# A change to a kernel

A Trainium2 kernel in raw Bass. Each change is traced through the code before it is run; then its result is given, and at the end why.

## The inputs

From the reference program:

~~~python
kernel_name = 'mk_rec_standalone_d1_rec_r8_24cf80'
~~~

The reference program's inputs, by name, type and shape:

~~~text
r_target_item: int32 [256, 2]
r_hist_item: int32 [256, 200, 2]
r_neg_hist_item: int32 [256, 200, 2]
r_hist_valid_lens: int32 [256]
r_sparse_feature: int32 [256, 8]
L0_rec_dense_feature: float32 [256, 16]
L0_rec_emb: float32 [12500, 32]
L0_rec_gru_wih: float32 [192, 64]
L0_rec_gru_whh: float32 [192, 64]
L0_rec_gru_bih: float32 [192]
L0_rec_gru_bhh: float32 [192]
L0_rec_augru_wih: float32 [192, 64]
L0_rec_augru_whh: float32 [192, 64]
L0_rec_augru_bih: float32 [192]
L0_rec_augru_bhh: float32 [192]
L0_rec_att_w1: float32 [256, 64]
L0_rec_att_b1: float32 [64]
L0_rec_att_w2: float32 [64, 16]
L0_rec_att_b2: float32 [16]
L0_rec_att_w3: float32 [16, 1]
L0_rec_att_b3: float32 [1]
L0_rec_bn_gamma: float32 [336]
L0_rec_bn_beta: float32 [336]
L0_rec_dnn_w1: float32 [336, 256]
L0_rec_dnn_b1: float32 [256]
L0_rec_dnn_w2: float32 [256, 128]
L0_rec_dnn_b2: float32 [128]
L0_rec_out_w: float32 [128, 1]
L0_rec_out_b: float32 [1]
~~~

## The kernel

This version passes the check below. Parts that the changes do not touch are left out, as marked.

~~~python
from contextlib import ExitStack
import concourse.bass as bass
from concourse import mybir
F32 = mybir.dt.float32
BF16 = mybir.dt.bfloat16
I32 = mybir.dt.int32
U32 = mybir.dt.uint32
ALU = mybir.AluOpType
ACT = mybir.ActivationFunctionType
AX = mybir.AxisListType
B, T, E, V = 256, 200, 32, 12500
D = 2 * E
HALF = D
P = 128
NSP = 8
ND = 16
# ... lines 17 to 20 left out
UN = 8
BODIES = T // UN
# ... lines 23 to 29 stand in the diff
               att_w3, att_b3, bn_par, w1, b1, w2, b2, out_w, out_b, out):
    ctx = ExitStack()
    with ctx:
        def sb(name, shape, dt=F32):
            return ctx.enter_context(nc.sbuf_tensor(name, shape, dt))
        def bank(name):
            return ctx.enter_context(nc.psum_tensor(name, [P, 512], F32))
        def sem(name):
            return ctx.enter_context(nc.semaphore(name))
# ... lines 39 to 45 left out
        def early(shape, dt=F32, rows_=P):
            n = 1
            for k in shape:
                n *= k
            words = n if dt != BF16 else n // 2
            flat = hist_a[:, :, :].rearrange("p k d -> p (k d)")[0:rows_, spare[0]:spare[0] + words]
            spare[0] += words
            assert spare[0] <= (UN + 1 + T) * D
            flat = flat if dt == F32 else flat.bitcast(dt)
            return flat if len(shape) == 1 else flat.rearrange("p (a b) -> p a b", a=shape[0])
# ... lines 56 to 70 left out
        above = early([B])
# ... lines 72 to 74 left out
        ends_i = sb("ends_i", [1, 2], I32)
        ends_f = sb("ends_f", [1, 2])
# ... lines 77 to 90 stand in the diff
        ab2 = sb("ab2", [P, 1])
        aw3 = sb("aw3", [P, 8])
# ... lines 93 to 106 left out
        att_bc = sb("att_bc", [P, 2 * UN, 2 * D])
        r_t = sb("r_t", [P, 2 * D])
        z_t = sb("z_t", [P, 2 * D])
        az_t = sb("az_t", [P, 2 * D])
        m_t = sb("m_t", [P, 2 * D])
        n_t = sb("n_t", [P, 2 * D])
        v_t = sb("v_t", [P, 2 * D])
        keep_t = sb("keep_t", [P, 2 * D])
        state = sb("state", [P, 2, 2 * D])
# ... lines 116 to 136 left out
        bank_r = [bank(f"bank_r{q}") for q in range(2)]
        bank_z = [bank(f"bank_z{q}") for q in range(2)]
        bank_n = [bank(f"bank_n{q}") for q in range(2)]
        turn_bank = [bank_r[1], bank_z[1]]
        bank_1 = bank("bank_1")
        bank_2 = bank("bank_2")
        att_dram = nc.dram_tensor("att_dram", [2, 2, 2 * T + UN, D], F32, kind="Internal").ap()
        s_ints = sem("s_ints")
        s_weights = sem("s_weights")
        s_dnn = sem("s_dnn")
        s_consts = sem("s_consts")
# ... lines 148 to 159 left out
        s_filed = sem("s_filed")
        s_permt = sem("s_permt")
        s_permc = sem("s_permc")
        s_query = sem("s_query")
# ... lines 164 to 169 stand in the diff
        s_l1 = [sem(f"s_l1_{c}") for c in range(2)]
        s_l1q = [sem(f"s_l1q_{c}") for c in range(2)]
# ... lines 172 to 182 left out
        s_hist = sem("s_hist")
        s_stored = sem("s_stored")
# ... lines 185 to 187 left out
        s_feat = sem("s_feat")
        s_dt = sem("s_dt")
# ... lines 190 to 215 left out
        alone = Steps("alone")
        aug_a = Steps("aug_a")
        gru_b = Steps("gru_b")
        both = Steps("both")
        def cols(tile, pair, off=0, u=0):
            if not pair:
                return tile[:, off + u % 2 * D:off + (u % 2 + 1) * D]
            four = tile[:, off:off + 4 * D].rearrange("p (k d) -> p k d", d=D)
            return four[:, 0:4:3, :] if u % 2 == 0 else four[:, 1:3, :]
        def chain_cols(c, off, u):
            at = off + (u % 2 if c == 0 else 1 - u % 2) * D
            return slice(at, at + D)
        def own(tile, pair):
            return tile[:, :].rearrange("p (c d) -> p c d", d=D) if pair else tile[:, 0:D]
        def blocks(tile, first, n):
            flat = tile[:, :, :].rearrange("p k d -> p (k d)")
            return flat[:, bass.ds(limited(first * D, 0, flat.shape[1] - n * D), n * D)]
        def b_slot(top, u):
            return top - 1 - u
        def pair_of_states(c, base, u):
            return blocks(hist_a, base + (UN + 1 + u), 2) if c == 0 else blocks(slot_x, b_slot(base, u + 1), 2)
        def pair_of_inputs(c, base, u):
            return blocks(slot_x, base + u, 2) if c == 0 else blocks(slot_x, b_slot(base, u + 1), 2)
# ... lines 239 to 251 left out
        def _(sp):
            sp.dma_start(lrow_i, lens_row).then_inc(s_ints, 16)
# ... lines 254 to 260 stand in the diff
            sp.dma_start(ab2[:, :], att_b2).then_inc(s_weights, 16)
            sp.dma_start(aw3[:, :], att_w3).then_inc(s_weights, 16)
            sp.dma_start(ab3[:, :], att_b3).then_inc(s_weights, 16)
# ... lines 264 to 308 left out
            at = held(sp, "first_at", (n_b & 1) * UN, 0, UN)
            load_att(1, 0, at, s_bc_both)
            with sp.Fori(0, n_rest) as i:
                first_a = held(sp, "next_a", (n_b + i + 1) * UN, UN, 2 * T)
                first_b = held(sp, "next_b", (i + 1) * UN, UN, T)
                at = held(sp, "next_at", ((n_b + i + 1) & 1) * UN, 0, UN)
                sp.wait_ge(both.az_ok, i * UN + 1)
                sp.wait_ge(s_bc, n_b * 32 + 32)
# ... lines 317 to 324 left out
        def _(pool):
            nc.gpsimd.memset(ident[:, :], 0.0).then_inc(s_consts, 1)
# ... lines 327 to 332 stand in the diff
                           allow_small_or_imprecise_dtypes=True).then_inc(s_consts, 1)
            nc.gpsimd.iota(pos_rank[:, 0:P], pattern=[[1, P]], base=0, channel_multiplier=0,
                           allow_small_or_imprecise_dtypes=True).then_inc(s_consts, 1)
            nc.gpsimd.iota(pos_rank[:, P:B], pattern=[[-1, P]], base=B - 1, channel_multiplier=0,
                           allow_small_or_imprecise_dtypes=True).then_inc(s_consts, 1)
            nc.gpsimd.iota(slot_no[:, :], pattern=[[1, T]], base=0, channel_multiplier=0,
                           allow_small_or_imprecise_dtypes=True).then_inc(s_consts, 1)
# ... lines 340 to 386 left out
        def _(pe):
            mm = nc.tensor.matmul
            pe.wait_ge(s_perm, 1)
            for c in range(2):
                for k in range(2):
                    last = mm(bank_r[c][:, 0:IDX + MISC], perm[:, k, c * P:(c + 1) * P],
# ... lines 393 to 395 left out
            for k in range(2):
                last = mm(bank_z[0][0:1, k * P:(k + 1) * P], ends[:, k:k + 1], ident[:, :], start=True, stop=True)
            last.then_inc(s_sorted, 1)
            for c in range(2):
                for k in range(2):
                    last = nc.tensor.transpose(bank_n[c][:, k * P:(k + 1) * P], perm[:, k, c * P:(c + 1) * P],
                                               ident[:, :])
            last.then_inc(s_permt, 1)
            pe.wait_ge(s_dnn, 128)
            for k in range(2):
                last = mm(bank_2[0:ND, 256:512], dense_sb[:, k, :], perm[:, k, :], start=k == 0, stop=k == 1)
            last.then_inc(s_dt, 1)
            def turn(m, k, q):
                pe.wait_ge(s_pair[2 * k + q], m * 64 + 64)
                if q == 0 and not (isinstance(m, int) and m == 0):
                    pe.wait_ge(s_filed, m * 8 + (4 * k - 3))
# ... lines 412 to 431 stand in the diff
                pe.wait_ge(s_qh[c], m)
                pe.wait_ge(s_a1[c], m)
                to = bank_1[:, 0:P]
                mm(to, aw1[:, 1, :], states, start=True, stop=False)
                mm(to, aw1[:, 3, :], qh[:, p % 2, :, :], start=False, stop=True).then_inc(s_l1[c], 1)
            def att_layer2(c, p, m):
                pe.wait_ge(s_a1[c], m + 1)
                mm(bank_2[:, 0:P], aw2[:, p, :], att1[:, :], start=p == 0, stop=p == 3,
                   skip_group_check=True).then_inc(s_l2[c], 1)
            def att_layer3(c, body1):
# ... lines 442 to 447 stand in the diff
                for q in range(2):
                    turn(0, k, q)
            pe.wait_ge(s_filed, 5)
            seed_rz(0, GRU, 0, pair_of_inputs(0, 0, 0))
            seed_n(0, GRU, 0, pair_of_inputs(0, 0, 0))
            pe.wait_ge(s_target, 64)
            nc.tensor.transpose(bank_1[:, 0:P], target[:, :, :].rearrange("p c d -> p (c d)"),
                                ident[:, :]).then_inc(s_query, 1)
            pe.wait_ge(s_qcopy, 4)
            pe.wait_ge(s_feat, 1)
            for c in range(2):
                last = mm(bank_2[:, c * D:(c + 1) * D], aw1[:, 0, :], query[c][:, :], start=True, stop=True)
            last.then_inc(s_hq, 1)
            pe.wait_ge(s_hqs, 2)
            n_slots, n_more = bounds(pe)
            n_b = pe.snap(n_more + 1)
            def phase1(i, turning):
# ... lines 465 to 473 stand in the diff
                        turn(i + 1, u // 4, u // 2 % 2)
                    if u == 2:
                        att_layer3(0, i + 1)
                    m = i * 4 + (u // 2 + 1)
                    if u % 2 == 0:
                        att_layer1(0, pair_behind(0, base, base - UN, u), (u // 2 - 1) % 4, m)
# ... lines 480 to 485 left out
                    if u % 2 == 0:
                        if u == 2:
                            pe.wait_ge(s_filed, i * 8 + 9)
# ... lines 489 to 503 left out
            def att_turn(c, bank_):
                pe.wait_ge(s_prob[c], 1)
                flat = prob[:, :, :].rearrange("p s t -> p (s t)")
                for k in range(4):
                    n = min(P, 2 * T - k * P)
# ... lines 509 to 533 stand in the diff
                    att_layer1(0, pair_of_states(0, T - UN, UN - 2), 3, BODIES * 4 + 1)
                if u == 1:
                    att_layer2(0, 3, BODIES * 4 + 1)
                if u == 2:
                    att_layer3(0, BODIES + 1)
                if u == 4:
# ... lines 540 to 546 stand in the diff
                    att_layer1(1, pair_behind(1, first_top, None, u - 1), u // 2 - 1, u // 2)
                if u == 4:
# ... lines 549 to 553 left out
            with pe.Fori(0, n_more) as j:
                i = pe.snap(limited(j + 1, 1, BODIES - 1))
                base, ba = pe.snap(j * UN + UN), pe.snap(j * UN)
                top = pe.snap(limited(n_slots * UN - base, UN, 2 * T))
                for u in range(UN):
                    chain_step(aug_a, 0, AUG, u, ba + (u + 1))
                    if u % 2 == 0:
                        chain_seed(gru_b, 1, GRU, base + u, pair_of_inputs(1, top, u))
                    else:
# ... lines 563 to 575 stand in the diff
            first = pe.snap(sp_min(pe, "first_pair", done, T - UN))
            for u in range(UN):
                chain_step(aug_a, 0, AUG, u, ba + (u + 1))
# ... lines 579 to 586 left out
                if u == 0:
                    pe.wait_ge(gru_b.state_ok, n_b * UN + 1)
# ... lines 589 to 598 left out
                if u % 2 and u < UN - 1:
                    chain_seed(aug_a, 0, AUG, ba + (u + 1), pair_of_states(0, ba, u + 1))
            n_rest = pe.snap(sp_max(pe, BODIES - n_b, n_b))
            with pe.Fori(0, n_rest) as i:
                base = pe.snap(sp_min(pe, "pair", (n_b + i) * UN, T - UN))
                begun = pe.snap(i * UN)
                top = pe.snap(limited(n_slots * UN - begun, UN, 2 * T))
# ... lines 606 to 612 stand in the diff
                    h = state[:, u % 2, :]
                    add_state(cols(bank_n[q], True, 4 * D, u), gw[:, 9 + N_, :], h).then_inc(both.n_mm, 1)
                    add_state(cols(bank_z[q], True, 0, u), gw[:, 9 + Z_, :], h).then_inc(both.z_mm, 1)
                    if u % 2 == 0:
                        seed_all(1 - q, AUG, 0, pair_of_states(0, base, u + 2))
# ... lines 618 to 621 left out
            for c in range(2):
                for k in range(2):
                    last = nc.tensor.transpose(bank_1[:, (2 * c + k) * P:(2 * c + k + 1) * P],
                                               sparse[:, c, k * P:(k + 1) * P], ident[:, :])
            last.then_inc(s_spt, 1)
            pe.wait_ge(s_norm, 1)
            for m in range(2):
                for k, rows_ in enumerate((P, P, D + ND)):
                    last = mm(bank_r[m][:, 0:B], w1_sb[0:rows_, k, m * P:(m + 1) * P], fnorm[k][0:rows_, :],
# ... lines 631 to 645 left out
        def _(act):
            A = nc.scalar.activation
            def file_piece(m, k, n):
# ... lines 649 to 652 left out
                dst = slot_x[s * D:(s + 1) * D, bass.ds(m * UN + (4 * k + e), 2, step=2), :]
                A(dst, src, ACT.Copy).then_inc(s_filed, 1)
            def sig_r(s, bank_, u, pair, t1):
                act.wait_ge(s.r_mm, t1)
                A(own(r_t, pair), cols(bank_, pair, 0, u), ACT.Sigmoid).then_inc(s.r_ok, 1)
            def sig_z(s, bank_, u, pair, t1):
                act.wait_ge(s.z_mm, t1)
                A(own(z_t, pair), cols(bank_, pair, 0, u), ACT.Sigmoid).then_inc(s.z_ok, 1)
            def tanh(s, bank_, u, pair, t1):
                act.wait_ge(s.pre_ok, t1)
                A(own(n_t, pair), cols(bank_, pair, 0, u), ACT.Tanh).then_inc(s.n_ok, 1)
            def att_relu1(c, m):
                act.wait_ge(s_l1q[c], m)
                act.wait_ge(s_l2[c], m)
                A(att1[:, :], bank_1[:, 0:P], ACT.Relu).then_inc(s_a1[c], 1)
            def att_relu2(c, seen):
                act.wait_ge(s_l2[c], seen)
# ... lines 670 to 676 stand in the diff
                last = A(perm_t[:, c, :], bank_n[c][:, 0:B], ACT.Copy)
            last.then_inc(s_permc, 1)
            act.wait_ge(s_dt, 1)
            A(feat[2][D:D + ND, :], bank_2[0:ND, 256:512], ACT.Copy).then_inc(s_feat, 1)
# ... lines 681 to 689 left out
            n_b = act.snap(n_more + 1)
            def phase1(i, turning):
                base = act.snap(i * UN) if not isinstance(i, int) else i * UN
# ... lines 693 to 715 left out
            def exps(c):
                act.wait_ge(s_max[c], 1)
                for s in range(2):
                    last = A(prob[:, s, :], score[c][:, s, UN:], ACT.Exp, bias=smx[:, s:s + 1],
                             accum_out=ssum[:, s:s + 1])
                last.then_inc(s_exp[c], 1)
# ... lines 722 to 735 stand in the diff
                    att_relu2(0, BODIES * 4 + 2)
                if u == 3:
# ... lines 738 to 740 left out
            with act.Fori(0, n_more) as j:
                i = act.snap(limited(j + 1, 1, BODIES - 1))
                base, ba = act.snap(j * UN + UN), act.snap(j * UN)
# ... lines 744 to 750 left out
            ba = act.snap(limited(n_more * UN, UN, T - UN))
# ... lines 752 to 766 left out
            A(std[:, :], mv[:, :, 1], ACT.Sqrt).then_inc(s_std, 1)
            act.wait_ge(s_h1, 1)
            for m in range(2):
                A(h1[:, m, :], bank_r[m][:, 0:B], ACT.Relu, bias=b1_sb[:, m:m + 1]).then_inc(s_h1c, 1)
            act.wait_ge(s_h2, 1)
            A(h2[:, :], bank_z[0][:, 0:B], ACT.Relu, bias=b2_sb[:, :]).then_inc(s_h2c, 1)
        @block.vector
        def _(dve):
            v = nc.vector
            count = [0]
            def link(ins):
                count[0] += 1
# ... lines 779 to 785 stand in the diff
            link(v.tensor_scalar(key_col[:, 0:1], iota_p[:, :], 0.0, None, ALU.add))
            link(v.tensor_scalar(key_col[:, 1:2], iota_p[:, :], float(P), None, ALU.add))
            link(v.scalar_tensor_tensor(key_col[:, :], lcol_i[:, :], float(B), key_col[:, :], ALU.mult, ALU.add))
# ... lines 789 to 795 left out
            at = IDX + MISC - 1
# ... lines 797 to 819 left out
            n_b = dve.snap(n_more + 1)
# ... lines 821 to 823 left out
            for f in range(2):
                link(v.tensor_tensor(rows[:, f, 0:T], srt[:, 0, 0:IDX].rearrange("p (k f) -> p f k", f=2)[:, f, :],
                                     from_b[:, 0:T, f], ALU.subtract))
                link(v.tensor_tensor(rows[:, f, 0:T], rows[:, f, 0:T], keep_a, ALU.mult))
                link(v.tensor_tensor(slot_idx[:, 0:T, f], rows[:, f, 0:T], from_b[:, 0:T, f], ALU.add))
            v.memset(slot_idx[:, 2 * T:, :], 0)
# ... lines 830 to 856 stand in the diff
            v.memset(hist_a[:, UN + 1 + T:, :], 0.0)
            v.memset(qh[:, :, :, :], 0.0)
            v.memset(att1[:, :], 0.0)
            v.memset(att2[:, :], 0.0)
# ... lines 861 to 867 stand in the diff
                v.memset(v_t[:, k:k + 1], 0.0).then_inc(free, 1)
            v.memset(z_t[:, :], 0.0).then_inc(s_setup, 1)
            dve.wait_ge(s_hq, 1)
            for c in range(2):
                v.tensor_scalar(hq[c][:, :], bank_2[:, c * D:(c + 1) * D], ab1[:, :], None,
                                ALU.add).then_inc(s_hqs, 1)
            def sums(s, bank_, u, pair, t1):
                dve.wait_ge(s.r_ok, t1)
                dve.wait_ge(s.n_mm, t1)
                v.tensor_tensor(own(m_t, pair), cols(bank_, pair, 4 * D, u), own(r_t, pair),
                                ALU.mult).then_inc(s.mul_ok, 1)
                dve.wait_ge(s.mul_ok, t1)
                v.tensor_tensor(cols(bank_, pair, 0, u), own(m_t, pair), cols(bank_, pair, 0, u),
                                ALU.add).then_inc(s.pre_ok, 1)
# ... lines 882 to 892 stand in the diff
                dve.wait_ge(both.z_ok, t1)
                a = blocks(att_bc, flip * (UN * 2) + 2 * u, 2)
# ... lines 895 to 927 stand in the diff
                                ALU.mult).then_inc(s_qh[c], 1)
            def att_add_query(c, m):
                twice = hq[c][:, :].rearrange("p (o d) -> p o d", o=1).to_broadcast([P, 2, D])
                to = bank_1[:, 0:P].rearrange("p (o d) -> p o d", o=2)
                dve.wait_ge(s_l1[c], m)
                v.tensor_tensor(to, to, twice, ALU.add).then_inc(s_l1q[c], 1)
            def file_scores(c, i, body1):
                dve.wait_ge(s_l3[c], body1)
                src = bank_2[:, P:P + 8].rearrange("p (g s) -> p s g", s=2)
                for e in range(2):
                    at = e if c == 0 else 1 - e
                    to = limited(i * UN + at, 0, T + at)
                    last = v.tensor_copy(score[c][:, :, bass.ds(to, 4, step=2)], src[e * D:(e + 1) * D])
                last.then_inc(s_sc[c], 1)
            def masks(c):
                for s in range(2):
                    last = v.tensor_scalar(mask[:, s, :], slot_no[0:D, 0:T], len_f[:, c, s:s + 1], None, ALU.is_lt)
# ... lines 945 to 952 left out
            def normalise(c):
                dve.wait_ge(s_exp[c], 1)
                link(v.reciprocal(ssum[:, :], ssum[:, :]))
                for s in range(2):
                    last = v.scalar_tensor_tensor(prob[:, s, :], prob[:, s, :], ssum[:, s:s + 1], mask[:, s, :],
                                                  ALU.mult, ALU.mult)
                last.then_inc(s_prob[c], 1)
            def copy_turned(c, bank_):
# ... lines 961 to 963 left out
                v.tensor_copy(prob_t[0:left, 3, :], bank_[0:left, 3 * D:4 * D]).then_inc(s_ptc[c], 1)
            masks(0)
            def phase1(i):
                base = dve.snap(i * UN) if not isinstance(i, int) else i * UN
                for u in range(UN):
                    t1 = base + (u + 1)
                    sums(alone, bank_n[u // 2 % 2], u, False, t1)
# ... lines 971 to 977 stand in the diff
                        dve.wait_ge(s_hist, base + (u + 2))
                        att_query(0, pair_behind(0, base, None, u + 1), u // 2)
# ... lines 980 to 987 left out
            v.memset(state[:, 0, D:2 * D], 0.0).then_inc(gru_b.state_ok, 1)
            v.memset(state[:, 0, 0:D], 0.0).then_inc(aug_a.state_ok, 1)
            first_top = limited(n_slots * UN, T + UN, 2 * T)
            for u in range(UN):
                def between():
                    if u % 2 == 0:
                        dve.wait_ge(s_stored, u + 2)
# ... lines 995 to 1001 stand in the diff
                    file_scores(0, BODIES, BODIES + 1)
                    score_max(0)
# ... lines 1004 to 1009 left out
            with dve.Fori(0, n_more) as j:
                i = dve.snap(limited(j + 1, 1, BODIES - 1))
                base, ba = dve.snap(j * UN + UN), dve.snap(j * UN)
                top = dve.snap(limited(n_slots * UN - base, UN, 2 * T))
                flip = dve.snap(j & 1)
                dve.wait_ge(s_bc, i * 32)
                for u in range(UN):
                    def between():
                        if u % 2 == 0:
                            dve.wait_ge(s_stored, base + (u + 2))
                            att_query(1, pair_behind(1, top, top + UN, u), (u // 2 - 1) % 4)
                        else:
# ... lines 1022 to 1035 stand in the diff
                if u == 1:
                    att_add_query(1, n_b * 4)
                if u == 3:
                    file_scores(1, n_b, n_b)
# ... lines 1040 to 1044 left out
            dve.wait_ge(aug_a.state_ok, n_b * UN + 1)
            dve.wait_ge(s_bc, n_b * 32 + 32)
            link(v.memset(state[:, 0, D:2 * D], 0.0))
            v.tensor_copy(v_t[:, :], state[:, 0, :]).then_inc(both.v_ok, 1)
            v.memset(keep_t[:, :], 0.0).then_inc(both.keep_ok, 1)
            v.memset(m_t[:, :], 0.0).then_inc(both.state_ok, 1)
            n_rest = dve.snap(sp_max(dve, BODIES - n_b, n_b))
            with dve.Fori(0, n_rest) as i:
                begun = dve.snap(i * UN)
                flip = dve.snap((n_b + i) & 1)
# ... lines 1055 to 1102 left out
def kernel(**inputs):
# ... lines 1104 to 1109 left out
    two = lambda a: np.ascontiguousarray(a.reshape(2, P, -1).transpose(1, 0, 2))
    ints = np.concatenate([hist.reshape(B, -1), x["r_target_item"], x["r_sparse_feature"], lens[:, None],
                           hist[:, ::-1].reshape(B, -1)], axis=1)
    gate_w, gate_b = [], []
# ... lines 1114 to 1129 left out
    three = lambda a: np.ascontiguousarray(pad(a[order]).reshape(3, P, -1).transpose(1, 0, 2))
    arrays = {
        "lens_row": np.broadcast_to(lens[None, :], (P, B)),
        "lens_col": lens.reshape(2, P).T,
        "ints": two(ints),
# ... lines 1135 to 1141 stand in the diff
        "att_b2": np.concatenate([x["L0_rec_att_b2"]] * 8)[:, None],
        "att_w3": aw3,
        "att_b3": np.broadcast_to(x["L0_rec_att_b3"][None, :], (D, 1)),
        "bn_par": three(np.stack([x["L0_rec_bn_gamma"], x["L0_rec_bn_beta"]], axis=1)),
# ... lines 1146 to 1160 left out
~~~

## The check

Each version is built for the chip and then run in the instruction-level simulator with its race detector on. The run must end, and the outputs must be finite and agree with the reference within bounds. A version can fail by a data race, a semaphore race, a deadlock, NaN or inf, wrong values, a read of memory that it has not written, or a refusal by the build. The simulator fills memory that was never written with NaN and refuses most reads of bytes that still belong to an earlier tile.

## Change 1, to the kernel above

~~~diff
--- before.py
+++ after.py
@@ -23,7 +23,7 @@
 SLOTS = 2 * T
 MISC = 2 + NSP + 1
 IDX = 2 * T
-WARM = 2
+WARM = 1
 R_, Z_, N_ = 0, 1, 2
 GRU, AUG = 0, 1
 def build_dien(nc, lens_row, lens_col, ints, dense, emb, gate_w, gate_b, att_w1, att_b1, att_w2, att_b2,
@@ -77,14 +77,14 @@
         table_call = sb("table_call", [P, 1])
         past_stage = sb("past_stage", [P, 1])
         ident = sb("ident", [P, P])
-        ones_b = sb("ones_b", [P, P], BF16)
         gw = sb("gw", [P, 12, P])
-        minus_r = sb("minus_r", [P, P])
-        gb = early([12, P], rows_=3)
-        gbs = early([8, P], rows_=3)
-        gbr = early([8, P], rows_=3)
-        gb1 = early([8, P], BF16, rows_=3)
-        bias_w = sb("bias_w", [P, 8, P], BF16)
+        minus_r = sb("minus_r", [P, 2, P])
+        gb_col = sb("gb_col", [P, 12])
+        bias_col = sb("bias_col", [P, 8])
+        parts = early([3, 8])
+        part_b = early([8], BF16)
+        bias_t = sb("bias_t", [P, P], BF16)
+        pick = sb("pick", [P, 8, P], BF16)
         aw1 = sb("aw1", [P, 4, P])
         ab1 = sb("ab1", [P, 1])
         aw2 = sb("aw2", [P, 4, P])
@@ -164,6 +164,8 @@
         s_qcopy = sem("s_qcopy")
         s_hq = sem("s_hq")
         s_hqs = sem("s_hqs")
+        s_parts = sem("s_parts")
+        s_bt = sem("s_bt")
         s_setup = sem("s_setup")
         s_ztail = sem("s_ztail")
         s_qh = [sem(f"s_qh{c}") for c in range(2)]
@@ -254,7 +256,7 @@
             sp.dma_start(lcol_i[:, :], lens_col).then_inc(s_ints, 16)
             sp.dma_start(raw[:, :, :], ints).then_inc(s_ints, 16)
             sp.dma_start(gw[:, :, :], gate_w).then_inc(s_weights, 16)
-            sp.dma_start(gb[:, :, :], gate_b).then_inc(s_weights, 16)
+            sp.dma_start(gb_col[:, :], gate_b).then_inc(s_weights, 16)
             sp.dma_start(aw1[:, :, :], att_w1).then_inc(s_weights, 16)
             sp.dma_start(ab1[:, :], att_b1).then_inc(s_weights, 16)
             sp.dma_start(aw2[:, :, :], att_w2).then_inc(s_weights, 16)
@@ -327,6 +329,13 @@
             pool.wait_ge(s_consts, 1)
             nc.gpsimd.affine_select(out=ident[:, :], in_=ident[:, :], compare_op=ALU.not_equal, fill=1.0, base=0,
                                     pattern=[[-1, P]], channel_multiplier=1).then_inc(s_consts, 1)
+            nc.gpsimd.memset(pick[:, :, :], 0.0).then_inc(s_consts, 1)
+            pool.wait_ge(s_consts, 3)
+            for k in range(3):
+                nc.gpsimd.affine_select(out=pick[:, :, :], in_=pick[:, :, :], compare_op=ALU.not_equal, fill=1.0,
+                                        base=-8 * k, pattern=[[-1, 8], [0, P]],
+                                        channel_multiplier=1).then_inc(s_consts, 1)
+                pool.wait_ge(s_consts, 4 + k)
             nc.gpsimd.iota(iota_b, pattern=[[1, B]], base=0, channel_multiplier=0,
                            allow_small_or_imprecise_dtypes=True).then_inc(s_consts, 1)
             nc.gpsimd.iota(iota_p[:, :], pattern=[[1, 1]], base=0, channel_multiplier=1,
@@ -412,20 +421,25 @@
                 pair = fetched[:, 4 * k + 2 * q:4 * k + 2 * q + 2, :].rearrange("p k d -> p (k d)")
                 done = nc.tensor.transpose(turn_bank[k][:, P * q:P * (q + 1)], pair, ident[:, :])
                 done.then_inc(s_turned, 1)
+            def add_bias(dst, at, first, n):
+                mm(dst, bias_t[0:24, :], pick[0:24, first:first + n, :], start=at == 0, stop=True,
+                   skip_group_check=True)
             def seed(to, at, bias, w, x):
-                mm(to[:, at:at + P], bias_w[:, bias, :], ones_b[:, :], start=at == 0, stop=w is None,
-                   skip_group_check=True)
-                if w is not None:
-                    mm(to[:, at:at + P], gw[:, w, :], x, start=False, stop=True, skip_group_check=True)
+                add_bias(to[:, at:at + P], at, bias, 1)
+                mm(to[:, at:at + P], gw[:, w, :], x, start=False, stop=True, skip_group_check=True)
             def seed_rz(q, kind, at, x):
                 seed(bank_r[q], at, 4 * kind + R_, 6 * kind + R_, x)
                 seed(bank_z[q], at, 4 * kind + Z_, 6 * kind + Z_, x)
             def seed_n(q, kind, at, x):
-                seed(bank_n[q], at, 4 * kind + 2, 6 * kind + N_, x)
-                seed(bank_n[q], 4 * D + at, 4 * kind + 3, None, None)
+                two = bank_n[q][:, :].rearrange("p (o n) -> p o n", o=2)[:, :, at:at + P]
+                add_bias(two, at, 4 * kind + 2, 2)
+                mm(bank_n[q][:, at:at + P], gw[:, 6 * kind + N_, :], x, start=False, stop=True,
+                   skip_group_check=True)
             def seed_all(q, kind, at, x):
                 seed_rz(q, kind, at, x)
                 seed_n(q, kind, at, x)
+            def seed_plain(to, kind, g, x):
+                mm(to[:, 0:P], gw[:, 6 * kind + g, :], x, start=True, stop=True, skip_group_check=True)
             def add_state(dst, w, h):
                 return mm(dst, w, h, start=False, stop=True, skip_group_check=True)
             def att_layer1(c, states, p, m):
@@ -442,6 +456,12 @@
                 pe.wait_ge(s_a2[c], body1)
                 mm(bank_2[:, P:P + 8], att2[:, :], aw3[:, :], start=True, stop=True,
                    skip_group_check=True).then_inc(s_l3[c], 1)
+            def keep_clock(bank_, n):
+                for _ in range(n):
+                    mm(bank_[:, 0:2 * P], ident[:, :], gw[:, 0:2, :], start=True, stop=True, skip_group_check=True)
+            pe.wait_ge(s_parts, 1)
+            nc.tensor.transpose(bank_2[0:24, 0:P], parts.rearrange("p k g -> p (k g)"), ident[:, :]).then_inc(s_bt, 1)
+            keep_clock(bank_1, 8)
             pe.wait_ge(s_setup, 1)
             pe.wait_ge(s_permc, 1)
             for k in range(2):
@@ -465,9 +485,12 @@
                 base = pe.snap(i * UN) if not isinstance(i, int) else i * UN
                 for u in range(UN):
                     q, t1 = u // 2 % 2, base + (u + 1)
+                    pe.wait_ge(alone.keep_ok, t1)
+                    add_state(cols(bank_r[0], False, 0, u), minus_r[:, GRU, :], keep_t[:, 0:D])
+                    pe.wait_ge(alone.v_ok, t1)
+                    add_state(cols(bank_r[0], False, 0, u), gw[:, 3 + R_, :], v_t[:, 0:D]).then_inc(alone.r_mm, 1)
                     pe.wait_ge(alone.state_ok, t1)
                     h = state[:, u % 2, 0:D]
-                    add_state(cols(bank_r[0], False, 0, u), gw[:, 3 + R_, :], h).then_inc(alone.r_mm, 1)
                     add_state(cols(bank_n[q], False, 4 * D, u), gw[:, 3 + N_, :], h).then_inc(alone.n_mm, 1)
                     add_state(cols(bank_z[0], False, 0, u), gw[:, 3 + Z_, :], h).then_inc(alone.z_mm, 1)
                     if turning and u % 2:
@@ -509,25 +532,29 @@
                     last = nc.tensor.transpose(bank_[0:n, k * D:(k + 1) * D], flat[:, k * P:k * P + n],
                                                ident[0:D, 0:D])
                 last.then_inc(s_pt[c], 1)
-            def keep_clock(bank_, n):
-                w = bias_w[:, 0:4, :].rearrange("p g c -> p (g c)")
-                for _ in range(n):
-                    mm(bank_[:, :], ones_b[:, :], w, start=True, stop=True, skip_group_check=True)
             def chain_step(s, c, kind, u, t1):
                 pe.wait_ge(s.state_ok, t1)
                 h = state[:, u % 2, c * D:(c + 1) * D]
                 for to, off, g, done in ((bank_r, 0, R_, s.r_mm), (bank_n, 4 * D, N_, s.n_mm), (bank_z, 0, Z_, s.z_mm)):
                     add_state(to[c][:, chain_cols(c, off, u)], gw[:, 6 * kind + 3 + g, :], h).then_inc(done, 1)
             def chain_seed(s, c, kind, t1, x):
+                chain_seed_rz(s, c, kind, t1, x)
+                chain_seed_n(s, c, kind, t1, x)
+            def chain_seed_rz(s, c, kind, t1, x):
                 pe.wait_ge(s.r_ok, t1)
                 pe.wait_ge(s.z_ok, t1)
-                seed_rz(c, kind, 0, x)
+                seed_plain(bank_r[c], kind, R_, x)
+                seed_plain(bank_z[c], kind, Z_, x)
+            def chain_seed_n(s, c, kind, t1, x):
                 pe.wait_ge(s.n_ok, t1)
-                seed_n(c, kind, 0, x)
+                seed_plain(bank_n[c], kind, N_, x)
+            def chain_first(c, kind, x):
+                for g, to in ((R_, bank_r), (Z_, bank_z), (N_, bank_n)):
+                    seed_plain(to[c], kind, g, x)
             keep_clock(bank_n[0], WARM)
             pe.wait_ge(s_filed, n_slots * 8 + 1)
             first_top = limited(n_slots * UN, T + UN, 2 * T)
-            seed_all(1, GRU, 0, pair_of_inputs(1, first_top, 0))
+            chain_first(1, GRU, pair_of_inputs(1, first_top, 0))
             for u in range(UN):
                 chain_step(gru_b, 1, GRU, u, u + 1)
                 if u == 0:
@@ -540,7 +567,7 @@
                     att_turn(0, bank_r[0])
                 if u == 6:
                     pe.wait_ge(s_ptc[0], 1)
-                    seed_all(0, AUG, 0, pair_of_states(0, 0, 0))
+                    chain_first(0, AUG, pair_of_states(0, 0, 0))
                 if u < 6:
                     keep_clock(bank_n[0], WARM)
                 if u % 2 and u > 1:
@@ -563,13 +590,14 @@
                         if u == 3:
                             att_layer3(1, i)
                         att_layer1(1, pair_behind(1, top, top + UN, u - 1), (u // 2 - 1) % 4, i * 4 + u // 2)
+                        chain_seed_rz(aug_a, 0, AUG, ba + (u + 1), pair_of_states(0, ba, u + 1))
                     chain_step(gru_b, 1, GRU, u, base + (u + 1))
                     if u % 2 == 0:
                         if u == 4:
                             pe.wait_ge(s_sc[1], i)
                         att_layer2(1, (u // 2 - 2) % 4, j * 4 + (u // 2 + 3))
                     else:
-                        chain_seed(aug_a, 0, AUG, ba + (u + 1), pair_of_states(0, ba, u + 1))
+                        chain_seed_n(aug_a, 0, AUG, ba + (u + 1), pair_of_states(0, ba, u + 1))
             ba = pe.snap(limited(n_more * UN, UN, T - UN))
             done = pe.snap(limited(n_b * UN, UN, T))
             last_top = pe.snap(limited(n_slots * UN - ba, UN, 2 * T))
@@ -606,7 +634,7 @@
                 for u in range(UN):
                     q, t1 = 1 - u // 2 % 2, begun + (u + 1)
                     pe.wait_ge(both.keep_ok, t1)
-                    add_state(cols(bank_r[q], True, 0, u), minus_r[:, :], keep_t[:, :])
+                    add_state(cols(bank_r[q], True, 0, u), minus_r[:, AUG, :], keep_t[:, :])
                     pe.wait_ge(both.v_ok, t1)
                     add_state(cols(bank_r[q], True, 0, u), gw[:, 9 + R_, :], v_t[:, :]).then_inc(both.r_mm, 1)
                     pe.wait_ge(both.state_ok, t1)
@@ -670,7 +698,7 @@
                 A(att2[:, :], bank_2[:, 0:P], ACT.Relu, bias=ab2[:, :]).then_inc(s_a2[c], 1)
             def load_gate_functions():
                 A(table_call[:, :], iota_p[:, :], ACT.Sigmoid)
-            act.wait_ge(s_consts, 7)
+            act.wait_ge(s_consts, 11)
             load_gate_functions()
             act.wait_ge(s_permt, 1)
             for c in range(2):
@@ -722,14 +750,16 @@
                 load_gate_functions()
             def chain_step(s, c, u, t1, between=None):
                 mine, at = slice(c * D, (c + 1) * D), chain_cols(c, 0, u)
+                kind = AUG if c == 0 else GRU
+                r_bias, z_bias, n_bias = (bias_col[:, 4 * kind + g:4 * kind + g + 1] for g in range(3))
                 act.wait_ge(s.r_mm, t1)
-                A(r_t[:, mine], bank_r[c][:, at], ACT.Sigmoid).then_inc(s.r_ok, 1)
+                A(r_t[:, mine], bank_r[c][:, at], ACT.Sigmoid, bias=r_bias).then_inc(s.r_ok, 1)
                 if between:
                     between()
                 act.wait_ge(s.z_mm, t1)
-                A(z_t[:, mine], bank_z[c][:, at], ACT.Sigmoid).then_inc(s.z_ok, 1)
+                A(z_t[:, mine], bank_z[c][:, at], ACT.Sigmoid, bias=z_bias).then_inc(s.z_ok, 1)
                 act.wait_ge(s.pre_ok, t1)
-                A(n_t[:, mine], bank_n[c][:, at], ACT.Tanh).then_inc(s.n_ok, 1)
+                A(n_t[:, mine], bank_n[c][:, at], ACT.Tanh, bias=n_bias).then_inc(s.n_ok, 1)
             for u in range(UN):
                 chain_step(gru_b, 1, u, u + 1, (lambda: att_relu1(0, BODIES * 4 + 1)) if u == 1 else None)
                 if u == 1:
@@ -779,7 +809,7 @@
                 ins.then_inc(s_dve, 1)
                 dve.wait_ge(s_dve, count[0])
             dve.wait_ge(s_ints, 48)
-            dve.wait_ge(s_consts, 7)
+            dve.wait_ge(s_consts, 11)
             link(v.tensor_scalar(lrow_i, lrow_i, 0.0, float(T), ALU.max, ALU.min))
             link(v.tensor_scalar(lcol_i[:, :], lcol_i[:, :], 0.0, float(T), ALU.max, ALU.min))
             link(v.scalar_tensor_tensor(key_row, lrow_i, float(B), iota_b, ALU.mult, ALU.add))
@@ -830,27 +860,26 @@
             v.tensor_copy(slot_idx[:, T:2 * T, :].rearrange("p k f -> p (k f)"),
                           from_b[:, T:, :].rearrange("p k f -> p (k f)")).then_inc(s_table, 1)
             dve.wait_ge(s_weights, 128)
-            v.memset(bias_w[:, :, :].rearrange("p g c -> p (g c)").bitcast(F32), 0.0)
-            v.memset(ones_b[:, :], 1.0)
+            v.tensor_scalar(gw[:, Z_, :], gw[:, Z_, :], -1.0, None, ALU.mult)
+            v.tensor_scalar(gw[:, 3 + Z_, :], gw[:, 3 + Z_, :], -1.0, None, ALU.mult)
             for k in range(2):
-                link(v.tensor_tensor(gbs[:, 4 * k:4 * k + 2, :], gb[:, 6 * k:6 * k + 2, :],
-                                     gb[:, 6 * k + 3:6 * k + 5, :], ALU.add))
-                link(v.tensor_copy(gbs[:, 4 * k + 2:4 * k + 3, :], gb[:, 6 * k + 2:6 * k + 3, :]))
-                link(v.tensor_copy(gbs[:, 4 * k + 3:4 * k + 4, :], gb[:, 6 * k + 5:6 * k + 6, :]))
-            link(v.tensor_scalar(gbs[:, Z_, :], gbs[:, Z_, :], -1.0, None, ALU.mult))
-            link(v.tensor_scalar(gw[:, Z_, :], gw[:, Z_, :], -1.0, None, ALU.mult))
-            link(v.tensor_scalar(gw[:, 3 + Z_, :], gw[:, 3 + Z_, :], -1.0, None, ALU.mult))
-            link(v.tensor_scalar(minus_r[:, :], gw[:, 9 + R_, :], -1.0, None, ALU.mult))
-            link(v.tensor_copy(gb1[:, :, :], gbs[:, :, :]))
-            link(v.tensor_scalar(bias_w[0:3, :, :], gb1[:, :, :], ident[0:3, 0:1], None, ALU.mult))
-            link(v.tensor_tensor(gbr[:, :, :], gbs[:, :, :], gb1[:, :, :], ALU.subtract))
-            link(v.tensor_copy(gb1[:, :, :], gbr[:, :, :]))
-            flat_b = bias_w[0:3, :, :].rearrange("p g c -> p (g c)")
-            flat_1 = gb1[:, :, :].rearrange("p g c -> p (g c)")
-            link(v.scalar_tensor_tensor(flat_b, flat_1, ident[0:3, 1:2], flat_b, ALU.mult, ALU.add))
-            link(v.tensor_tensor(gbs[:, :, :], gbr[:, :, :], gb1[:, :, :], ALU.subtract))
-            link(v.tensor_copy(gb1[:, :, :], gbs[:, :, :]))
-            link(v.scalar_tensor_tensor(flat_b, flat_1, ident[0:3, 2:3], flat_b, ALU.mult, ALU.add))
+                v.tensor_scalar(minus_r[:, k, :], gw[:, 6 * k + 3 + R_, :], -1.0, None, ALU.mult)
+                v.tensor_tensor(bias_col[:, 4 * k:4 * k + 2], gb_col[:, 6 * k:6 * k + 2],
+                                gb_col[:, 6 * k + 3:6 * k + 5], ALU.add)
+                v.tensor_copy(bias_col[:, 4 * k + 2:4 * k + 3], gb_col[:, 6 * k + 2:6 * k + 3])
+                last = v.tensor_copy(bias_col[:, 4 * k + 3:4 * k + 4], gb_col[:, 6 * k + 5:6 * k + 6])
+            link(last)
+            link(v.tensor_scalar(bias_col[:, Z_:Z_ + 1], bias_col[:, Z_:Z_ + 1], -1.0, None, ALU.mult))
+            link(v.tensor_copy(part_b, bias_col[:, :]))
+            link(v.tensor_copy(parts[:, 0, :], part_b))
+            link(v.tensor_tensor(parts[:, 2, :], bias_col[:, :], parts[:, 0, :], ALU.subtract))
+            link(v.tensor_copy(part_b, parts[:, 2, :]))
+            link(v.tensor_copy(parts[:, 1, :], part_b))
+            link(v.tensor_tensor(parts[:, 2, :], parts[:, 2, :], parts[:, 1, :], ALU.subtract))
+            link(v.tensor_copy(part_b, parts[:, 2, :]))
+            v.tensor_copy(parts[:, 2, :], part_b).then_inc(s_parts, 1)
+            dve.wait_ge(s_bt, 1)
+            v.tensor_copy(bias_t[0:24, :], bank_2[0:24, 0:P])
             v.tensor_tensor(aw1[:, 1, :], aw1[:, 1, :], aw1[:, 2, :], ALU.subtract)
             v.tensor_tensor(aw1[:, 0, :], aw1[:, 0, :], aw1[:, 2, :], ALU.add)
             v.memset(hist_a[:, 0:UN + 1, :], 0.0)
@@ -861,7 +890,9 @@
             v.memset(feat[2][0:D, :], 0.0)
             v.memset(mv[:, :, :], 0.0)
             v.memset(state[:, 0, :], 0.0)
-            first_counts = [s_filed, s_hist, s_stored, s_stored, alone.state_ok, s_qh[0]]
+            v.memset(keep_t[:, :], 0.0)
+            link(v.memset(v_t[:, :], 0.0))
+            first_counts = [s_filed, s_hist, s_stored, s_stored, alone.state_ok, alone.v_ok, alone.keep_ok, s_qh[0]]
             for c in range(2):
                 first_counts += [s_a1[c], s_l2[c]]
             for k, free in enumerate(first_counts):
@@ -882,11 +913,11 @@
             def kept(s, n, w, before, t1):
                 return v.scalar_tensor_tensor(keep_t[:, 0:n], w[:, 0:n], -1.0, before, ALU.add,
                                               ALU.mult).then_inc(s.keep_ok, 1)
-            def new_state(s, n, w, after, t1, lead):
+            def new_state(s, n, w, after, t1):
                 dve.wait_ge(s.n_ok, t1)
                 v.tensor_tensor(v_t[:, 0:n], w[:, 0:n], n_t[:, 0:n], ALU.mult).then_inc(s.v_ok, 1)
-                dve.wait_ge(s.v_ok, t1 + lead)
-                dve.wait_ge(s.keep_ok, t1 + lead)
+                dve.wait_ge(s.v_ok, t1 + 1)
+                dve.wait_ge(s.keep_ok, t1 + 1)
                 v.tensor_tensor(after, v_t[:, 0:n], keep_t[:, 0:n], ALU.subtract).then_inc(s.state_ok, 1)
             def both_step(u, flip, t1):
                 sums(both, bank_n[1 - u // 2 % 2], u, True, t1)
@@ -895,33 +926,54 @@
                 v.tensor_tensor(az_t[:, :], z_t[:, :], a, ALU.mult).then_inc(both.az_ok, 1)
                 dve.wait_ge(both.az_ok, t1)
                 kept(both, 2 * D, az_t, state[:, u % 2, :], t1)
-                new_state(both, 2 * D, az_t, state[:, (u + 1) % 2, :], t1, 1)
-            def chain_step(s, c, u, t1, flip=None, between=None):
-                mine, w = slice(c * D, (c + 1) * D), (az_t, z_t)[c]
-                before, after = state[:, u % 2, mine], state[:, (u + 1) % 2, mine]
+                new_state(both, 2 * D, az_t, state[:, (u + 1) % 2, :], t1)
+            steps_of, weight = (aug_a, gru_b), (az_t, z_t)
+            def mine(c):
+                return slice(c * D, (c + 1) * D)
+            def op_mul(c, u, t1):
+                s, b = steps_of[c], 4 * (AUG, GRU)[c] + 3
+                dve.wait_ge(s.r_ok, t1)
+                dve.wait_ge(s.n_mm, t1)
+                v.scalar_tensor_tensor(m_t[:, mine(c)], bank_n[c][:, chain_cols(c, 4 * D, u)],
+                                       bias_col[:, b:b + 1], r_t[:, mine(c)], ALU.add, ALU.mult).then_inc(s.mul_ok, 1)
+            def op_pre(c, u, t1):
+                s, to = steps_of[c], bank_n[c][:, chain_cols(c, 0, u)]
+                dve.wait_ge(s.mul_ok, t1)
+                v.tensor_tensor(to, m_t[:, mine(c)], to, ALU.add).then_inc(s.pre_ok, 1)
+            def op_weigh(u, t1, flip):
+                dve.wait_ge(aug_a.z_ok, t1)
+                v.tensor_tensor(az_t[:, mine(0)], z_t[:, mine(0)], blocks(att_bc, flip * (UN * 2) + 2 * u, 1),
+                                ALU.mult).then_inc(aug_a.az_ok, 1)
+            def op_keep(c, u, t1):
+                s = steps_of[c]
+                dve.wait_ge(aug_a.az_ok if c == 0 else gru_b.z_ok, t1)
+                v.scalar_tensor_tensor(keep_t[:, mine(c)], weight[c][:, mine(c)], -1.0, state[:, u % 2, mine(c)],
+                                       ALU.add, ALU.mult).then_inc(s.keep_ok, 1)
+            def op_new(c, u, t1):
+                s = steps_of[c]
+                dve.wait_ge(s.n_ok, t1)
+                if c == 0:
+                    dve.wait_ge(s.az_ok, t1)
+                v.tensor_tensor(v_t[:, mine(c)], weight[c][:, mine(c)], n_t[:, mine(c)], ALU.mult).then_inc(s.v_ok, 1)
+            def op_state(c, u, t1):
+                s = steps_of[c]
                 if c == 1:
                     dve.wait_ge(s_stored, t1)
-                dve.wait_ge(s.r_ok, t1)
-                dve.wait_ge(s.n_mm, t1)
-                v.tensor_tensor(m_t[:, mine], bank_n[c][:, chain_cols(c, 4 * D, u)], r_t[:, mine],
-                                ALU.mult).then_inc(s.mul_ok, 1)
-                dve.wait_ge(s.mul_ok, t1)
-                to = bank_n[c][:, chain_cols(c, 0, u)]
-                v.tensor_tensor(to, m_t[:, mine], to, ALU.add).then_inc(s.pre_ok, 1)
-                dve.wait_ge(s.z_ok, t1)
+                dve.wait_ge(s.v_ok, t1)
+                dve.wait_ge(s.keep_ok, t1)
+                v.tensor_tensor(state[:, (u + 1) % 2, mine(c)], v_t[:, mine(c)], keep_t[:, mine(c)],
+                                ALU.subtract).then_inc(s.state_ok, 1)
+            def chain_step(c, u, t1, flip=None, between=None, whole=True):
+                op_mul(c, u, t1)
+                op_pre(c, u, t1)
                 if c == 0:
-                    v.tensor_tensor(az_t[:, mine], z_t[:, mine], blocks(att_bc, flip * (UN * 2) + 2 * u, 1),
-                                    ALU.mult).then_inc(s.az_ok, 1)
-                    dve.wait_ge(s.az_ok, t1)
-                v.scalar_tensor_tensor(keep_t[:, mine], w[:, mine], -1.0, before, ALU.add,
-                                       ALU.mult).then_inc(s.keep_ok, 1)
+                    op_weigh(u, t1, flip)
+                op_keep(c, u, t1)
                 if between:
                     between()
-                dve.wait_ge(s.n_ok, t1)
-                v.tensor_tensor(v_t[:, mine], w[:, mine], n_t[:, mine], ALU.mult).then_inc(s.v_ok, 1)
-                dve.wait_ge(s.v_ok, t1)
-                dve.wait_ge(s.keep_ok, t1)
-                v.tensor_tensor(after, v_t[:, mine], keep_t[:, mine], ALU.subtract).then_inc(s.state_ok, 1)
+                if whole:
+                    op_new(c, u, t1)
+                    op_state(c, u, t1)
             def att_query(c, states, p):
                 twice = query[c][:, :].rearrange("p (o d) -> p o d", o=1).to_broadcast([P, 2, D])
                 v.tensor_tensor(qh[:, p % 2, :, :], twice, states.rearrange("p (o d) -> p o d", o=2),
@@ -971,7 +1023,7 @@
                     dve.wait_ge(alone.z_ok, t1)
                     kept(alone, D, z_t, state[:, u % 2, 0:D], t1)
                     after = state[:, (u + 1) % 2, 0:D]
-                    new_state(alone, D, z_t, after, t1, 0)
+                    new_state(alone, D, z_t, after, t1)
                     dve.wait_ge(alone.state_ok, t1 + 1)
                     v.tensor_copy(blocks(hist_a, base + (UN + 1 + u), 1), after).then_inc(s_hist, 1)
                     if u % 2:
@@ -995,7 +1047,7 @@
                         att_query(1, pair_behind(1, first_top, None, u), u // 2 - 1)
                     else:
                         att_add_query(1, u // 2)
-                chain_step(gru_b, 1, u, u + 1, None, between if u > 1 else None)
+                chain_step(1, u, u + 1, None, between if u > 1 else None, u < UN - 1)
                 if u == 0:
                     att_add_query(0, BODIES * 4 + 1)
                 if u == 2:
@@ -1022,14 +1074,27 @@
                             if u == 3:
                                 file_scores(1, i, i)
                             att_add_query(1, i * 4 + u // 2)
-                    chain_step(aug_a, 0, u, ba + (u + 1), flip)
-                    chain_step(gru_b, 1, u, base + (u + 1), None, between)
+                    ta, tb = ba + (u + 1), base + (u + 1)
+                    op_mul(0, u, ta)
+                    op_new(1, u - 1, base + u)
+                    op_pre(0, u, ta)
+                    op_state(1, u - 1, base + u)
+                    op_weigh(u, ta, flip)
+                    op_mul(1, u, tb)
+                    op_keep(0, u, ta)
+                    op_new(0, u, ta)
+                    op_pre(1, u, tb)
+                    op_state(0, u, ta)
+                    between()
+                    op_keep(1, u, tb)
+            op_new(1, UN - 1, n_b * UN)
+            op_state(1, UN - 1, n_b * UN)
             ba = dve.snap(limited(n_more * UN, UN, T - UN))
             last_top = dve.snap(limited(n_slots * UN - ba, UN, 2 * T))
             flip = dve.snap(n_more & 1)
             dve.wait_ge(s_bc, n_b * 32)
             for u in range(UN):
-                chain_step(aug_a, 0, u, ba + (u + 1), flip)
+                chain_step(0, u, ba + (u + 1), flip)
                 if u == 0:
                     dve.wait_ge(s_stored, n_b * UN + 2)
                     att_query(1, pair_of_states(1, last_top, UN - 2), 3)
@@ -1135,7 +1200,7 @@
         "dense": two(x["L0_rec_dense_feature"]),
         "emb": x["L0_rec_emb"],
         "gate_w": np.stack(gate_w, axis=1),
-        "gate_b": np.stack([np.stack(gate_b)] * 3),
+        "gate_b": np.stack(gate_b, axis=1),
         "att_w1": np.stack([_twice(w1[k * D:(k + 1) * D]) for k in range(4)], axis=1),
         "att_b1": np.concatenate([x["L0_rec_att_b1"]] * 2)[:, None],
         "att_w2": aw2,
~~~

### Trace

1. The diff, in order:
- `WARM` goes 2 to 1.
- `ones_b`, `gb`, `gbs`, `gbr`, `gb1` and `bias_w` go. `gb_col`, `bias_col`, early `parts` and `part_b`, `bias_t`, `pick` and a two-kind `minus_r` come.
- Semaphores `s_parts` and `s_bt` are added, and the `gate_b` DMA now fills `gb_col`.
- Pool builds `pick`, and the `s_consts` totals become 11.
- PE: `add_bias`, `seed_n` over two column groups, `seed_plain`, a transpose into `bank_2[0:24, 0:P]`, and `keep_clock(bank_1, 8)`.
- PE phase 1 forms r from `keep_t` and `v_t`. The chains seed without bias, with rz and n split.
- ACT adds biases from `bias_col`.
- DVE: new bias setup, initial counts for `alone.v_ok` and `alone.keep_ok`, `new_state` without `lead`, and the chain split into `op_*` and interleaved.
- Host: `gate_b` becomes [P, 12].

2. Pool counts. The ident memset gives 1, its select 2, the pick memset 3, and three selects 4, 5, 6, each followed by its wait. Five iotas give 11, which matches both `wait_ge(s_consts, 11)` lines. Select k fills 1 where p - 8k - g = 0, so rows 0 to 23 hold `pick[8k+g, g, :] = 1`.

3. Bias parts. `parts` flattens to column 8*part+g, and its transpose gives rows 8*part+g, matching `pick`. The residuals are bias - p0, then minus p1, each rounded through `part_b`. Every one of these operations is linked, so three bf16 pieces are summed in fp32. The first bias loop writes disjoint columns, and `link(last)` precedes the negation of column `Z_`. The in-order Vector queue makes that last completion cover the earlier operations. Values agree.

4. Is `parts` overwritten too soon, since it lies in `hist_a`? DVE runs `dve.wait_ge(s_bt, 1)` before `v.memset(hist_a[:, 0:UN + 1, :], 0.0)`, and `s_bt` rides on the transpose that reads `parts`. Closed. `bias_t` is written before the memset that increments `s_setup`, and PE waits for that before any seed.

5. PSUM written bits. `seed_n` at 0 clears bank_n and writes columns 0:128 and 256:384; at 128 it writes 128:256 and 384:512 with `start=False` onto clear bits. `seed_plain` with `start=True` clears the bank and writes only 0:128. The first `add_state` at 256+ then finds clear bits and overwrites, which is wanted, since `op_mul` adds `bias_col[:, b:b + 1]` before multiplying by r. The Trainium skill's PSUM page gives exactly this overwrite on a clear bit.

6. Phase 1. At t1 = 1, `keep_ok` and `v_ok` are 1 from `first_counts`, and both tiles are zero. Step t1 raises them to t1+1, which `new_state` waits for. May DVE overwrite `keep_t` while PE reads it? `kept` follows `alone.z_ok` >= t1, whose z matmul is issued after both r matmuls. May PE write bank_r[0] under ACT? `keep_ok` >= t1 follows DVE's wait on r_ok of the previous step. Both hold.

7. Interleaved chains. After the first eight steps, step u=7 is not whole, so gru_b.state_ok is 8. For j=0, base=8, u=0: `op_new(1, -1, 8)` waits n_ok 8, then `op_state(1, -1, 8)` writes state index 0, the right parity, and raises the count to 9. PE's `chain_step(gru_b, ..., 9)` then proceeds. A middle trip, u=3: `op_mul(1, 3, base+4)` needs r_ok, which ACT gives before its `att_relu1`; DVE's `between` comes after `op_new(0, 3)`, whose tanh ACT has already issued. At the end, `op_state(1, 7, n_b*8)` gives n_b*8+1, the value PE waits for at u=0. No cycle in the printed part. `att_query`'s wait for `s_stored` base+u+2 follows the `op_state` that feeds that store.

8. `chain_seed_rz` moved earlier waits r_ok and z_ok of ba+u+1. Both precede ACT's wait for pre_ok, so it neither blocks nor overlaps ACT's reads of bank_r[0] and bank_z[0]. `chain_seed_n` keeps the n_ok wait.

9. Legality. `scalar_tensor_tensor` takes one PSUM tensor, a [P,1] scalar and one SBUF tensor, all fp32. The [24,128] by [24,256] bf16 matmul outputs 256 fp32 columns in one bank. SBUF grows by under 1 KiB; the full sum is not printed.

10. Who else is on bank_2 when the new transpose lands? PE issues the dense matmul into `bank_2[0:ND, 256:512]` with `s_dt`. ACT then runs `A(feat[2][D:D + ND, :], bank_2[0:ND, 256:512], ACT.Copy).then_inc(s_feat, 1)`. Formerly the next PE write to bank_2 was the hq matmul, after `pe.wait_ge(s_feat, 1)`. The new transpose writes `bank_2[0:24, 0:P]` after only `pe.wait_ge(s_parts, 1)`. Partitions 0 to 15 lie in the same quadrant and the same 2 KiB bank, though the columns are disjoint.

11. Does `s_parts` carry ACT's read? It comes from DVE after `s_weights` 128 and the linked bias operations. None of the printed DVE waits before it (`s_ints`, `s_consts`, `s_weights`, `s_dve`, `s_bt`) names `s_feat`. A wait on `s_permc` would not help, since that increment precedes the feat copy. Lines 797 to 819 of the DVE stream are left out. If `s_dnn` is late, `s_parts` may already be 1, and PE runs the transpose straight behind the dense matmul, just as `s_dt` releases ACT.

12. The same holds for DVE: `v.tensor_copy(bias_t[0:24, :], bank_2[0:24, 0:P])` waits for `s_bt` only, so it too may read bank_2 beside ACT's read. The skill's PSUM page says any two of these engines on one bank and quadrant collide, disjoint columns and read against read included. `keep_clock(bank_1, 8)` has no such neighbour.

13. Weighing. Arithmetic, counts and chain order close. The unclosed place is bank_2: PE's transpose and DVE's copy against ACT's feat copy, with the `s_feat` wait standing after both. It depends on the checker ordering bank accesses rather than catching only actual overlap, and on no hidden wait. The forecast is a bank conflict reported as a data race, held with moderate confidence.

Verdict before the run: it fails with a data race (chance of passing: 45 in 100).

### Result

The version failed with a data race.

~~~text
PsumBankConflict: PSUM bank conflict (core 0): PE WRITE(bank_2) and the earlier Activation READ(bank_2) both use PSUM bank 7, partitions 0-31, and nothing orders them: the earlier instruction is Activation instruction #4 and engine PE is only synchronized with Activation instructions through #0.
Prior Instruction I-1937 : ACT Activation wait:S[s_dt]>=1 out=[dt.float32@feat2_set+16384:[[256, 16], [1, 256]]] in=[dt.float32@bank_2_set+256:[[512, 16], [1, 256]], 0, 1, 0] func=ActivationFunctionType.Copy  update:S[s_feat]++1
Current Instruction I-716 :  PE Matmult wait:S[s_parts]>=1 out=[dt.float32@bank_2_set:[[512, 24], [1, 128]]] in=[dt.float32@ident_set:[[128, 128], [1, 128]], dt.float32@hist_a_set+9248:[[13504, 128], [1, 24]]] start_tensor_calc=True stop_tensor_calc=True is_transpose=True tile_size=(128, 32) tile_position=(0, 0)  update:S[s_bt]++1
~~~

## Trying a fix

Step 10 found it. `PE WRITE(bank_2)` is the `s_parts`-gated transpose I-716; `Activation READ(bank_2)` is the feat copy I-1937, instruction #4, while PE is synchronized only through #0. PE needs `s_feat` before the transpose; `s_bt` then orders step 12's DVE copy as well.

~~~diff
--- before.py
+++ after.py
@@ -461,4 +461,5 @@
                     mm(bank_[:, 0:2 * P], ident[:, :], gw[:, 0:2, :], start=True, stop=True, skip_group_check=True)
             pe.wait_ge(s_parts, 1)
+            pe.wait_ge(s_feat, 1)
             nc.tensor.transpose(bank_2[0:24, 0:P], parts.rearrange("p k g -> p (k g)"), ident[:, :]).then_inc(s_bt, 1)
             keep_clock(bank_1, 8)
~~~

The feat copy raises `s_feat` before PE may write `bank_2`, and DVE reads only after `s_bt`. No cycle arises: that copy needs `s_consts`, `s_permt` and `s_dt`, all raised earlier. No count or space total changes, and the later `s_feat` wait simply holds. The next `bank_2` write follows `s_setup`, so follows DVE's copy. The main risk is a second fault in the interleaved chains, many of whose neighbouring lines are left out. Chance of passing: 77 in 100.

The patched version passed the check.

The pass confirms that the added wait closes the conflict and that no second fault stopped this run; it does not show a chip's behaviour, as the patched version was not run on one. It is a cure that keeps the whole change. It gives up the overlap of ACT's feat copy with the transpose and the `keep_clock(bank_1, 8)` matmuls behind it.

## Why change 1 failed

The Trainium skill's PSUM page gives the rule: two engines in one bank and quadrant at once raise `PSUM_COLLISION`, disjoint columns included, and colliding reads can return wrong data. Before the change, the next PE write to `bank_2` was the `hq` matmul, protected by the `pe.wait_ge(s_feat, 1)` ahead of it. A chip would be harmed whenever the two accesses overlap in time; that overlap was not run.

The trace in hindsight. The forecast before the run was right, and steps 10 and 11 decided it. Step 3 is false in "Every one of these operations is linked": the last, `v.tensor_copy(parts[:, 2, :], part_b).then_inc(s_parts, 1)`, is not, and PE's wait on `s_parts` covers it instead. Step 11 also lists `s_bt` among the DVE waits before `s_parts`, which is false: `dve.wait_ge(s_bt, 1)` stands after that increment. Its conclusion is unchanged. The doubt in step 11 over left-out DVE lines, and the doubt in step 13 whether the checker demands order, are settled by the message. Step 12's second pair, DVE's copy to `bias_t` beside ACT's read, is not named by the message; the patched version closes it too, because `s_bt` now follows `s_feat`.

To carry over. When a change adds or moves a PSUM access, list every other engine's access to that bank and quadrant, reads included and whatever the columns, and check that each one is ordered before or after the new access, by a wait that covers it, directly or through a chain of waits.
